# A change to a kernel

A Trainium2 kernel in raw Bass. Each change is traced through the code before it is run; then its result is given, and at the end why.

## The inputs

From the reference program:

~~~python
kernel_name = 'mk_pixart_resid_d1_seqx_r4_3ef942'
~~~

The reference program's inputs, by name, type and shape:

~~~text
x: float32 [8, 512, 256]
ctx_1024: float32 [8, 64, 256]
condB_tau: float32 [8]
fside_BxS2_0: float32 [8, 64]
L0_xcond_Wq: float32 [256, 256]
L0_xcond_bq: float32 [256]
L0_xcond_Wk: float32 [256, 256]
L0_xcond_bk: float32 [256]
L0_xcond_Wv: float32 [256, 256]
L0_xcond_bv: float32 [256]
L0_xcond_Wo: float32 [256, 256]
L0_xcond_bo: float32 [256]
L0_ffn_ln1_w: float32 [256]
L0_ffn_ln2_w: float32 [256]
L0_ffn_Wq: float32 [256, 256]
L0_ffn_bq: float32 [256]
L0_ffn_Wk: float32 [256, 64]
L0_ffn_bk: float32 [64]
L0_ffn_Wv: float32 [256, 64]
L0_ffn_bv: float32 [64]
L0_ffn_qn_w: float32 [16]
L0_ffn_kn_w: float32 [16]
L0_ffn_Wg: float32 [16, 16]
L0_ffn_bg: float32 [16]
L0_ffn_Wo: float32 [256, 256]
L0_ffn_bo: float32 [256]
L0_ffn_Wr: float32 [256, 8]
L0_ffn_br: float32 [8]
L0_ffn_W1: float32 [8, 256, 1024]
L0_ffn_b1: float32 [8, 1024]
L0_ffn_W2: float32 [8, 512, 256]
L0_ffn_b2: float32 [8, 256]
~~~

## The kernel

This version passes the check below. Parts that the changes do not touch are left out, as marked.

~~~python
from contextlib import ExitStack
import numpy as np
import concourse.bass as bass
from concourse import mybir
F32 = mybir.dt.float32
F32R = mybir.dt.float32r
BF16 = mybir.dt.bfloat16
I32 = mybir.dt.int32
U32 = mybir.dt.uint32
ALU = mybir.AluOpType
ACT = mybir.ActivationFunctionType
X = mybir.AxisListType.X
P = 128
B, L, D = 8, 512, 256
S = 64
H, E = 16, 16
KV = 4
HS = H + KV
QKV = (H + 2 * KV) * E
NE, HID = 8, 512
C = D // P
T = L // P
TT = B * T
N = B * L
NT = TT + NE - 1
PAIRS = H // 2
LN_EPS, RMS_EPS = 1e-5, 1e-6
SCALE = 0.25
HI_MASK = -4096
# ... lines 30 to 32 left out
    at, n = {}, 0
    for name, width in parts:
        at[name] = (n, width)
        n += width
    return at, n
CONST, CONST_N = columns([
    ("ident", P), ("causal", P), ("before", P), ("ones", P), ("same_head", P), ("row", P),
    ("head_of", PAIRS), ("half", 2), ("part", 3), ("cos", T * E // 2), ("sin", T * E // 2), ("negsin", T * E // 2),
# ... lines 41 to 47 stand in the diff
CTX, CTX_N = columns([("c_k", D), ("c_v", D), ("ctx", B * S)])
class Steps:
    def __init__(self, sem, names):
        self.sem, self.names = sem, list(names)
        self.n = len(self.names)
        self.index = {name: i for i, name in enumerate(self.names)}
        assert len(self.index) == self.n
    def value(self, b, name):
        return b * self.n + (self.index[name] + 1)
def wait(eng, steps, b, name):
    v = steps.value(b, name)
    if isinstance(v, int) and v <= 0:
# ... lines 60 to 70 stand in the diff
TILES4 = range(T)
ST0, ST1 = ["stk0", "stq0", "stq1", "stq2", "stq3"], ["stk1", "stq4", "stq5", "stq6", "stq7"]
ST_ACT = ST0[0::2] + ST1[1::2]
NEWTON = [f"{op}{k}" for k in range(3) for op in ("newton_a", "newton_b", "newton_c")]
FRONT_PE = in_order(AT, [("xT", ["xT0", "xT1"]), ("cq", ["cq0", "cq1"])]
# ... lines 76 to 78 left out
                    + [("wo", ["wo0", "wo1"]), ("hT", ["hT0", "hT1"]), ("qkv0", ["qkv0", "qkv1"]), ("qkv1", ["qkv2", "qkv3"]),
                       ("st0", ST0), ("st1", ST1)])
# ... lines 81 to 97 stand in the diff
MASKS = [f"m{s}{v}" for s in range(PAIRS) for v in range(3)]
QUADS = PAIRS // 2
ATTENDED = [f"pv{q}{kb}" for q in range(QUADS) for kb in range(T)]
# ... lines 101 to 107 stand in the diff
for names in (ST0, ST1):
    for i, name in enumerate(names):
# ... lines 110 to 116 left out
def build(nc, ins, out):
    with ExitStack() as ctx:
        def sb(name, shape, dt=F32):
            return ctx.enter_context(nc.sbuf_tensor(name, shape, dt))
        def sem(name):
            return ctx.enter_context(nc.semaphore(name))
# ... lines 123 to 127 left out
        tile_expert = sb("tile_expert", [P, NT + 1], I32)
        rows_in = sb("rows_in", [P, 2, 1], I32)
# ... lines 130 to 140 stand in the diff
            used[0] += n
            v = arena[:, at:at + n]
            if len(shape) == 2:
                return v.rearrange("p (a b) -> p a b", a=shape[0])
            if len(shape) == 3:
                return v.rearrange("p (a b c) -> p a b c", a=shape[0], b=shape[1])
# ... lines 147 to 154 stand in the diff
        vbd = take(PAIRS, 2 * E)
        x_in = take(T, D)
# ... lines 157 to 174 stand in the diff
        h2 = take(T, D)
        h2T = gate
        stats = take(3, T, 6)
        mv = take(3, T, 2)
        tiny = take(12, T)
        cmax = take(2, H)
        qk_ms = take(HS * T)
        qk_rs = take(HS * T)
# ... lines 183 to 188 stand in the diff
        delta_s = arena[0:3, stack_at + B * S:stack_at + 2 * B * S]
        delta_parts = arena[0:3, stack_at + 2 * B * S:stack_at + 4 * B * S].bitcast(BF16).rearrange("p (k n) -> p k n", k=4)
# ... lines 191 to 193 left out
        def wait_apart(eng, steps, b, name):
            wait(eng, steps, b, name)
            if eng is nc.gpsimd:
                nc.gpsimd.tensor_tensor(carrier[:, 1:2], half_power[0:1, 0:1], half_power[0:1, 0:1], ALU.mult)
            else:
                nc.vector.memset(carrier[:, 0:1], 0.0)
        def cst(name, rows=P):
            a, n = CONST[name]
            return const[0:rows, a:a + n]
        def prm(name, rows=P):
            a, n = PAR[name]
            return par[0:rows, a:a + n]
# ... lines 206 to 210 left out
            return ctxw[:, :, a:a + n]
        ident = cst("ident")
# ... lines 213 to 220 stand in the diff
        v_dve, n_dve = Steps(sem("values_dve"), ["v"]), Steps(sem("attention_dve"), ["rec0", "n0", "rec1", "n1"])
        b_pe, b_act = Steps(sem("back_pe"), BACK_PE), Steps(sem("back_act"), BACK_ACT)
        b_dve, b_pool = Steps(sem("back_dve"), BACK_DVE), Steps(sem("back_pool"), BACK_POOL)
        x_loaded = sem("x_loaded")
# ... lines 225 to 252 left out
        at = [0]
# ... lines 254 to 272 left out
        res = take2(2, D)
# ... lines 274 to 277 left out
        at[0] = hot_at
        row_hot = take2(TT, P)
        tile_hot = take2(TT, 2, NT + 1)
        w_ready = [sem(f"expert{e}_loaded") for e in range(NE)]
        r_pe, r_dve = sem("routing_pe"), sem("routing_dve")
        up_pe, down_pe = Steps(sem("up_pe"), ["gT", "u"]), Steps(sem("down_pe"), ["aT", "y"])
        up_act, down_act = Steps(sem("up_act"), ["gT", "res"]), Steps(sem("down_act"), ["sig", "aT"])
        m_dve = Steps(sem("expert_dve"), ["ub", "act", "y_b2", "y"])
        m_pool = Steps(sem("expert_rows_pool"), ["in"])
        m_pool_out = Steps(sem("expert_rows_out_pool"), ["out"])
        rows_got = [sem(f"rows_got{d}") for d in range(2)]
        out_stored = [sem(f"out_stored{d}") for d in range(2)]
        def expert_weights(sp, e):
            sp.dma_start(wex[:, e, 0:C * 2 * HID].rearrange("p (c n) -> p c n", c=C),
# ... lines 292 to 302 stand in the diff
        def pe_routing(pe):
            pe.wait_ge(r_dve, R_HOT)
            hot = small[2].rearrange("p t e -> p (t e)")
            nc.tensor.matmul(ps_f[:, 0, 0:TT * NE], cst("before"), hot, start=True, stop=True)
            nc.tensor.matmul(ps_f[:, 1, 0:TT * NE], cst("ones"), hot, start=True, stop=True).then_inc(r_pe, 1)
# ... lines 308 to 313 left out
        def dve_routing(dve):
            count = [0]
            def done(inst):
                count[0] += 1
                inst.then_inc(r_dve, 1)
                dve.wait_ge(r_dve, count[0])
# ... lines 320 to 348 left out
            square = small[7].rearrange("p t e -> p (t e)")[:, 0:NE * NE].rearrange("p (a b) -> p a b", a=NE)
# ... lines 350 to 357 left out
            row = rsmall[:, 4, 0:TT]
# ... lines 359 to 366 left out
            done(tt(row_hot, cst("row").unsqueeze(1).to_broadcast([P, TT, P]), in_tile_f.unsqueeze(2).to_broadcast([P, TT, P]), ALU.is_equal))
# ... lines 368 to 521 left out
        def pe_transposes(unit, b, blocks):
            for i, blk in enumerate(blocks):
                last = nc.tensor.transpose(fb(unit)[:, i * P:(i + 1) * P], blk, ident)
            last.then_inc(f_pe.sem, 1)
# ... lines 526 to 541 left out
        def pe_front(pe, p, b):
            def at(stage):
                return p == AT[stage]
# ... lines 545 to 551 stand in the diff
                                     start=True, stop=False)
                    nc.tensor.matmul(fb(f"cs{t}{g}").rearrange("p (h s) -> p h s", h=PAIRS), ones3[:],
                                     delta3[:, bass.ds(b * S, S)].unsqueeze(1).to_broadcast([3, PAIRS, S]),
                                     start=False, stop=True).then_inc(f_pe.sem, 1)
            def probs_T(t):
                wait(pe, f_act, b, f"cexp{t}")
                for g in range(2):
                    bank_free(pe, f"cT{t}{g}", b)
# ... lines 560 to 566 stand in the diff
                        stationary = cst("pair_ones") if kind else vbd[:, j, :]
                        rows, a = 2 * E * (j % 4), (2 * kind + j // 4) * P
                        last = nc.tensor.matmul(fb(f"co{t}")[rows:rows + 2 * E, a:a + P], stationary, cpT[:, j, :],
# ... lines 570 to 576 stand in the diff
            if at("cq"):
                wait(pe, f_act, b, "xT1")
                for g in range(C):
# ... lines 580 to 583 left out
                    last.then_inc(f_pe.sem, 1)
# ... lines 585 to 603 left out
            if at("hT"):
                wait(pe, f_act, b, "h")
# ... lines 606 to 608 left out
            for k in range(2):
                if at(f"qkv{k}"):
                    wait(pe, f_act, b, "hT1")
                    for t in (2 * k, 2 * k + 1):
                        bank_free(pe, f"qkv{t}", b)
                        for c in range(C):
                            last = nc.tensor.matmul(fb(f"qkv{t}")[:, 0:QKV], xnT[:, c, t * P:(t + 1) * P], w("qkv")[:, c, :],
                                                    start=(c == 0), stop=(c == C - 1))
# ... lines 617 to 627 stand in the diff
                wait(pe, *((f_act if unit in ST_ACT else f_dve), b, unit))
                if s % 4 == 0:
                    unit = f"stk{s // 4}"
                    wait(pe, *((f_act if unit in ST_ACT else f_dve), b, unit))
# ... lines 632 to 688 left out
        def attend_at(p, i, attn, back):
            quad, kb = p // 6, p % 6 - 1
            if kb not in range(T):
                return None
# ... lines 693 to 699 stand in the diff
                        pe_scores(pe, i, p // 3, u)
                tile = attend_at(p, i, attn, back)
                if tile:
                    pe_attended(pe, *tile)
                if back:
                    pe_back(pe, p, i - 1)
# ... lines 706 to 718 stand in the diff
        def act_front(act, p, b):
            def at(stage):
                return p == AT[stage]
            if at("xT"):
                wait(act, f_pe, b - 1, "qkv3")
                act_evacuate(xnT[:, 0, :], "xT0", b)
                act_evacuate(xnT[:, 1, :], "xT1", b)
            for t in range(T):
                if at(f"cT{t}"):
                    if t:
                        wait(act, f_pe, b, f"co{t - 1}")
                    else:
                        wait(act, f_pe, b - 1, f"co{T - 1}")
                    for g in range(2):
                        act_evacuate(cpT[:, 4 * g:4 * g + 4, :].rearrange("p j q -> p (j q)"), f"cT{t}{g}", b)
            for t in range(T):
                if at(f"exp{t}"):
                    wait(act, f_dve, b, f"csub{t}1")
                    nc.scalar.activation(cs[:, t % 2, :], cs[:, t % 2, :], ACT.Exp).then_inc(f_act.sem, 1)
            if at("h"):
                wait(act, f_dve, b, "y")
                wait(act, f_pool, b, "rms")
                for t in range(T):
                    last = nc.scalar.activation(xn[:, t, :], y[:, bass.ds(b % 2, 1), t, :].rearrange("p a d -> p (a d)"), ACT.Copy,
                                                scale=tiny[:, 5, t:t + 1])
                last.then_inc(f_act.sem, 1)
# ... lines 745 to 750 stand in the diff
                        if n in ST_ACT:
                            st_evacuate(act, n, b)
        def st_evacuate(eng, n, b):
            wait(eng, f_pe, b, n)
            if n[2] == "k":
                m = int(n[3])
                wait(eng, a_pe, b - 1, f"s{4 * m + 3}{U - 1}")
                dst = sk[:, m, :]
            else:
                s = int(n[3])
                wait(eng, a_pe, b - 1, f"s{s}{U - 1}")
                dst = sq[:, s, :]
# ... lines 763 to 772 left out
        def act_back(act, p, b):
            if p == BACK_AT["z"]:
                wait(act, b_pe, b - 1, "lg")
                for c in range(C):
                    wait(act, b_pe, b, f"z{c}")
                    nc.scalar.activation(gate[:, c, :], ps_b, ACT.Tanh, bias=tiny[:, 6, 0:1], scale=0.5).then_inc(b_act.sem, 1)
            if p == BACK_AT["hT"]:
                wait(act, b_pe, b - 1, "lg")
# ... lines 781 to 787 stand in the diff
                        act_attn(act, i, p // 3, u)
                if back:
                    act_back(act, p, i - 1)
                if front:
                    act_front(act, p, i + 1)
        def dve_setup(dve):
            count = [0]
            def done(inst, then=True):
                count[0] += 1
                inst.then_inc(su_dve, 1)
                if then:
                    dve.wait_ge(su_dve, count[0])
# ... lines 800 to 803 left out
            for b in range(B):
                dve.wait_ge(su_pe, 2 + b)
                bank = ps_s[:, b % SCORE_BANKS, 0:D]
                done(nc.vector.tensor_tensor(v_all[:, b, :], bank, prm("c_bv"), ALU.add), False)
# ... lines 808 to 813 stand in the diff
            done(nc.vector.tensor_copy(delta_parts[:, 0, :], delta_r))
            done(nc.vector.tensor_tensor(delta_s, delta_r, delta_parts[:, 0, :], ALU.subtract))
# ... lines 816 to 823 left out
        def dve_stats(dve, k, src, b, st, names):
            for t in range(T):
                last = nc.vector.bn_stats(stats[:, k, t, :], src(t))
            last.then_inc(st.sem, 1)
            wait_apart(dve, st, b, names[0])
# ... lines 829 to 847 stand in the diff
                    wait(dve, f_pe, b, f"cq{g}")
                    nc.vector.tensor_scalar(cqT[:, g, :], fb(f"cq{g}"), prm("c_bq")[:, g:g + 1], prm("tau")[:, bass.ds(b, 1)],
                                            ALU.add, ALU.mult).then_inc(f_dve.sem, 1)
            def softmax_shift(t):
                wait(dve, f_pe, b, f"cs{t}1")
                nc.vector.tensor_reduce(cmax[:, t % 2, :], ps_f.rearrange("p g (h s) -> p (g h) s", h=PAIRS), X, ALU.max).then_inc(f_dve.sem, 1)
                wait(dve, f_dve, b, f"cmax{t}")
                wait(dve, f_pe, *((b, f"cT{t - 2}1") if t >= 2 else (b - 1, f"cT{t + 2}1")))
                for g in range(C):
                    nc.vector.tensor_tensor(cs[:, t % 2, g * L:(g + 1) * L].rearrange("p (h s) -> p h s", h=PAIRS),
                                            ps_f[:, g, :].rearrange("p (h s) -> p h s", h=PAIRS),
                                            cmax[:, t % 2, g * PAIRS:(g + 1) * PAIRS].unsqueeze(2).to_broadcast([P, PAIRS, S]),
                                            ALU.subtract).then_inc(f_dve.sem, 1)
            def normalise(t):
                wait(dve, f_pe, b, f"co{t}")
# ... lines 863 to 865 left out
                nc.vector.tensor_tensor(coT[:, :, t * P:(t + 1) * P], sums[:, 0], crec, ALU.mult).then_inc(f_dve.sem, 1)
            for t in range(T):
                if at(f"co{t}"):
                    normalise(t)
            for t in range(T):
# ... lines 871 to 877 stand in the diff
                    dve.wait_ge(rows_stored, (b - 1) * 32)
                for k in range(2):
                    wait(dve, f_pe, b, f"wo{k}")
                    nc.vector.tensor_tensor(x1[:, bass.ds(b % 2, 1), 2 * k:2 * k + 2, :].rearrange("p a t d -> p (a t) d"),
                                            fb(f"wo{k}").rearrange("p (t d) -> p t d", t=2), x_in[:, 2 * k:2 * k + 2, :],
                                            ALU.add).then_inc(f_dve.sem, 1)
                wait(dve, f_dve, b, "x1_1")
                wait_apart(dve, f_pool, b - 1, "meansq")
                dve_stats(dve, 1, lambda t: x1[:, bass.ds(b % 2, 1), t, :].rearrange("p a d -> p (a d)"), b, f_dve, ["ln2_stats"])
            if at("h"):
                wait(dve, f_pool, b, "ln2_rstd")
                wait(dve, b_pool, b - 2, "res")
# ... lines 890 to 894 left out
            for k in range(2):
                if not at(f"qkv{k}"):
                    continue
                if k == 0:
                    wait(dve, v_dve, b - 1, "v")
                    wait(dve, f_pool, b - 1, "sin2")
                for t in (2 * k, 2 * k + 1):
                    wait(dve, f_pe, b, f"qkv{t}")
                    nc.vector.tensor_tensor(qkv[:, t, :], fb(f"qkv{t}")[:, 0:QKV], prm("bqkv"), ALU.add).then_inc(f_dve.sem, 1)
            qk = qkv[:, :, 0:HS * E].rearrange("p t (h e) -> p t h e", e=E)
            ra = rope_a[:, :, :].rearrange("p t (h e) -> p t h e", e=E)
            flat_a = rope_a[:, :, :].rearrange("p t n -> p (t n)")
            flat_b = rope_b[:, :, :].rearrange("p t n -> p (t n)")
            if at("rope"):
                wait(dve, f_dve, b, "qkv3")
                cos = cst("cos").rearrange("p (t e) -> p t e", t=T)
                for half in range(2):
# ... lines 912 to 924 stand in the diff
                nc.vector.tensor_scalar(qk_rs.bitcast(I32), qk_ms.bitcast(I32), 1, None, ALU.logical_shift_right).then_inc(f_dve.sem, 1)
                wait(dve, f_dve, b, "half_bits")
                nc.vector.tensor_scalar(qk_rs.bitcast(I32), qk_rs.bitcast(I32), -1.0, float(0x5F375A86), ALU.mult, ALU.add).then_inc(f_dve.sem, 1)
                before = "guess"
                for k in range(3):
# ... lines 930 to 932 left out
                    nc.vector.tensor_tensor(qk_t, qk_t, qk_ms, ALU.mult).then_inc(f_dve.sem, 1)
                    wait(dve, f_dve, b, f"newton_b{k}")
# ... lines 935 to 968 stand in the diff
                        if n not in ST_ACT:
                            st_evacuate(dve, n, b)
        def dve_values(dve, b):
            wait(dve, f_dve, b, "qkv3")
# ... lines 973 to 983 left out
        def dve_back(dve, p, b):
# ... lines 985 to 989 left out
            if p == BACK_AT["wo"]:
                wait(dve, f_pool, b, "ybo")
                for k in range(2):
                    wait(dve, b_pe, b, f"wo{k}")
                    nc.vector.tensor_tensor(yb[:, 2 * k:2 * k + 2, :], ps_b.rearrange("p (t d) -> p t d", t=2), yb[:, 2 * k:2 * k + 2, :],
                                            ALU.add).then_inc(b_dve.sem, 1)
                wait(dve, b_dve, b, "in1")
                wait_apart(dve, b_pool, b - 1, "ms")
                dve_stats(dve, 2, lambda t: yb[:, t, :], b, b_dve, ["stats"])
            if p == BACK_AT["h2"]:
                wait(dve, b_pool, b, "rms")
                wait(dve, b_pe, b - 1, "hT1")
# ... lines 1002 to 1005 left out
                last.then_inc(b_dve.sem, 1)
            if p == BACK_AT["lg"]:
# ... lines 1008 to 1014 stand in the diff
                        dve_normalise(dve, i - 1, 1)
                    if attn:
                        dve_values(dve, i)
                if p == 17 and attn:
                    dve_normalise(dve, i, 0)
                if back:
# ... lines 1021 to 1079 stand in the diff
                    ew(rb[:, :, :, lo:lo + 8], qk[:, :, :, hi:hi + 8],
                       cst(name).rearrange("p (t e) -> p t e", t=T).unsqueeze(2).to_broadcast([P, T, HS, 8]), ALU.mult)
        def pool_mask(pool, b, s, v):
# ... lines 1083 to 1087 left out
            nc.gpsimd.tensor_tensor(d, d, cst("causal").unsqueeze(1).unsqueeze(1).to_broadcast([P, 2, d.shape[2], P]), ALU.mult).then_inc(a_pool.sem, 1)
        def pool_back(pool, p, b):
            def ew(dst, a, c, op):
                nc.gpsimd.tensor_tensor(dst, a, c, op).then_inc(b_pool.sem, 1)
            yb = y[:, bass.ds(b % 2, 1), :, :].rearrange("p a t d -> p (a t) d")
            xb = x1[:, bass.ds(b % 2, 1), :, :].rearrange("p a t d -> p (a t) d")
            if p == BACK_AT["rms"]:
                wait(pool, b_dve, b, "aggr")
# ... lines 1096 to 1112 stand in the diff
                if back:
# ... lines 1114 to 1119 stand in the diff
            sp.dma_start(const[:], ins["const"]).then_inc(loaded, 16)
            sp.dma_start(par, ins["par"]).then_inc(loaded, 16)
            sp.dma_start(delta_r, ins["delta"].to_broadcast([3, B * S])).then_inc(loaded, 16)
            sp.dma_start(ctxw, ins["ctxw"].rearrange("(c p) n -> p c n", p=P)).then_inc(loaded, 16)
            sp.dma_start(wgt, ins["wgt"].rearrange("(c p) n -> p c n", p=P)).then_inc(loaded, 16)
            def load_x(b):
                wait(sp, f_dve, b - 1, "x1_1")
                sp.dma_start(x_in, ins["x"][bass.ds(b * L, L), :].rearrange("(t p) d -> p t d", p=P)).then_inc(x_loaded, 16)
            def store_rows(b):
                rows = rows_dram[bass.ds(b * L, L), :].rearrange("(t p) d -> p t d", p=P)
                wait(sp, b_pool, b, "h2w")
                sp.dma_start(rows[:, :, 0:D], h2).then_inc(rows_stored, 16)
                wait(sp, b_pool, b, "res")
# ... lines 1133 to 1143 stand in the diff
        @block.tensor
        def _(pe):
            pe_setup(pe)
            pe.wait_ge(su_dve, SETUP_DVE)
# ... lines 1148 to 1151 left out
        def _(act):
            act.wait_ge(su_dve, SETUP_DVE)
# ... lines 1154 to 1168 left out
def shape_constants():
# ... lines 1170 to 1172 left out
    rows = {
        "ident": np.eye(P), "causal": p[:, None] <= p[None, :], "before": p[:, None] < p[None, :], "ones": np.ones((P, P)),
        "same_head": p[:, None] // E == p[None, :] // E, "row": np.tile(p, (P, 1)),
# ... lines 1176 to 1178 left out
        "tile_limit": np.tile(np.where(np.arange(TT) == 0, -1, P * np.arange(TT)), (P, 1)),
        "earlier": np.tile((np.arange(NE)[None, :] < np.arange(NE)[:, None]).reshape(1, -1), (P, 1)),
        "rank": np.tile(NE - np.arange(NE), (P, 1)), "tile_no": np.tile(np.arange(NT + 1), (P, 1)),
        "token": np.arange(TT)[None, :] * P + p[:, None],
        "pair_ones": p[:, None] // S == np.arange(2 * E) // E,
        "slot_ones": np.tile(np.arange(3 * E) // E == 1, (P, 1)),
    }
    return np.concatenate([rows[name].astype(np.float32) for name in CONST], axis=1)
def kernel(**inputs):
# ... lines 1188 to 1195 left out
    def row(v):
        return np.broadcast_to(v.reshape(1, -1), (P, v.size))
    def col(v):
# ... lines 1199 to 1205 stand in the diff
    wgt = np.concatenate([c["Wq"].T, c["Wo"].T, f["Wq"][:, cols], f["Wk"], f["Wv"], f["Wo"][rows_o, :], f["Wr"]], axis=1)
    ctxw = np.concatenate([c["Wk"].T, c["Wv"].T, a["ctx_1024"].reshape(B * S, D).T], axis=1)
# ... lines 1208 to 1218 left out
~~~

## The check

Each version is built for the chip and then run in the instruction-level simulator with its race detector on. The run must end, and the outputs must be finite and agree with the reference within bounds. A version can fail by a data race, a semaphore race, a deadlock, NaN or inf, wrong values, a read of memory that it has not written, or a refusal by the build. The simulator fills memory that was never written with NaN and refuses most reads of bytes that still belong to an earlier tile.

## Change 1, to the kernel above

~~~diff
--- before.py
+++ after.py
@@ -41,7 +41,7 @@
     ("tile_limit", TT), ("earlier", NE * NE), ("rank", NE), ("tile_no", NT + 1), ("token", TT), ("pair_ones", 2 * E), ("slot_ones", 3 * E),
 ])
 PAR, PAR_N = columns([
-    ("c_bo", D), ("bqkv", QKV), ("f_bo", D), ("ln2", D), ("qkn", HS * E), ("br", NE), ("c_bv", D),
+    ("c_bo", D), ("bqkv", QKV), ("f_bo", D), ("ln2", D), ("qkn", KV * E), ("qn", KV * E), ("br", NE), ("c_bv", D),
     ("tau", B), ("c_bq", C), ("c_bk", C), ("bg", 1), ("ln1", C), ("Wg", P),
 ])
 WGT, WGT_N = columns([("c_q", D), ("c_o", D), ("qkv", QKV), ("f_o", D), ("r", NE)])
@@ -60,11 +60,12 @@
         return
     eng.wait_ge(steps.sem, v)
 POINTS = 3 * PAIRS
-AT = {"ln1": 0, "xn": 1, "xT": 2, "cq": 3, "cs0": 4, "cs1": 5, "cT0": 6, "cs2": 7, "co0": 7, "cT1": 8, "cs3": 9, "co1": 9,
-      "cT2": 10, "co2": 11, "cT3": 11, "co3": 12, "wo": 13, "h": 14, "hT": 15, "qkv0": 16, "qkv1": 17,
-      "rope": 18, "norm": 18, "split0": 19, "st0": 20, "split1": 21, "st1": 23}
+AT = {"xT": 0, "cq": 1, "cs0": 2, "cs1": 3, "cT0": 4, "cs2": 5, "co0": 5, "cT1": 6, "cs3": 7, "co1": 7,
+      "cT2": 8, "co2": 9, "cT3": 9, "co3": 10, "wo": 11, "h": 12, "hT": 14, "qkv0": 15, "qkv1": 16,
+      "rope": 17, "norm": 18, "split": 19, "twice": 20, "st0": 21, "st1": 22}
 for t in range(T):
     AT[f"exp{t}"] = AT[f"cs{t}"] + 1
+HEAD_AT = {"ln1": 18, "kbd": 19, "xn": 20}
 BACK_AT = {"z": 6, "gated": 7, "wo": 8, "rms": 9, "h2": 10, "weight": 11, "hT": 13, "lg": 15}
 def in_order(at, stages):
     return [name for p in range(POINTS) for stage, names in stages if at[stage] == p for name in names]
@@ -81,17 +82,18 @@
 FRONT_ACT = in_order(AT, [("xT", ["xT0", "xT1"])]
                      + [(f"cT{t}", [f"cT{t}0", f"cT{t}1"]) for t in TILES4]
                      + [(f"exp{t}", [f"cexp{t}"]) for t in TILES4]
-                     + [("h", ["h"]), ("hT", ["hT0", "hT1"]), ("st0", [n for n in ST0 if n in ST_ACT]), ("st1", [n for n in ST1 if n in ST_ACT])])
-FRONT_DVE = in_order(AT, [("ln1", ["ln1_stats", "ln1_aggr"]), ("xn", ["xn"]), ("cq", ["cq0", "cq1"])]
+                     + [("h", ["h"]), ("hT", ["hT0", "hT1"]), ("qkv1", ["square"]), ("twice", ["twice0", "twice1"]), ("st0", [n for n in ST0 if n in ST_ACT]), ("st1", [n for n in ST1 if n in ST_ACT])])
+FRONT_DVE = in_order(AT, [("cq", ["cq0", "cq1"])]
                      + [(f"co{t}", [f"crec{t}", f"co{t}"]) for t in TILES4]
                      + [(f"cs{t}", [f"cmax{t}", f"csub{t}0", f"csub{t}1"]) for t in TILES4]
                      + [("wo", ["x1_0", "x1_1", "ln2_stats", "ln2_aggr"]), ("h", ["y"]), ("qkv0", ["qkv0", "qkv1"]), ("qkv1", ["qkv2", "qkv3"]),
-                        ("rope", ["cosmul", "rope", "square", "meansq", "qk_eps", "half_bits", "guess"] + NEWTON),
-                        ("norm", ["qnorm", "qweight"]), ("split0", ["hi0", "lo0"]), ("split1", ["hi1", "lo1"]),
+                        ("rope", ["cosmul", "meansq", "qk_eps", "half_bits", "guess"] + NEWTON),
+                        ("norm", ["rope", "qnorm", "kweight"]), ("split", ["hi0", "lo0", "hi1", "lo1"]),
                         ("st0", [n for n in ST0 if n not in ST_ACT]), ("st1", [n for n in ST1 if n not in ST_ACT])])
-FRONT_POOL = in_order(AT, [("ln1", ["ln1_eps", "ln1_rstd", "kbd"]), ("xn", ["vbd", "xbo"]),
-                           ("wo", ["ln2_eps", "ln2_rstd", "rstd2", "meansq", "meansq_eps", "rms"]),
+FRONT_POOL = in_order(AT, [("wo", ["ln2_eps", "ln2_rstd", "rstd2", "meansq", "rms_eps", "rms"]),
                            ("hT", ["ybo"]), ("rope", ["sin1", "sin2"])])
+HEAD_DVE = ["ln1_stats", "ln1_aggr", "xn"]
+HEAD_POOL = ["ln1_eps", "ln1_rstd", "kbd", "vbd", "xbo"]
 U = 6
 UNITS = [f"s{s}{u}" for s in range(PAIRS) for u in range(U)]
 POINT_UNITS = [(0, 1), (2, 3), (4, 5)]
@@ -101,7 +103,7 @@
 BACK_PE = in_order(BACK_AT, [("z", ["z0", "z1"]), ("wo", ["wo0", "wo1"]), ("hT", ["hT0", "hT1"]), ("lg", ["lg"])])
 BACK_ACT = in_order(BACK_AT, [("z", ["gate0", "gate1"]), ("hT", ["hT0", "hT1"])])
 BACK_DVE = in_order(BACK_AT, [("gated", ["gated"]), ("wo", ["in0", "in1", "stats", "aggr"]), ("h2", ["h2"]), ("lg", ["lg"])])
-BACK_POOL = in_order(BACK_AT, [("rms", ["msq", "ms", "ms_eps", "rms"]), ("h2", ["res"]), ("weight", ["h2w"])])
+BACK_POOL = in_order(BACK_AT, [("rms", ["msq", "ms", "rms_eps", "rms"]), ("h2", ["res"]), ("weight", ["h2w"])])
 FRONT_BANK = {}
 for name in FRONT_PE:
     FRONT_BANK[name] = int(name[-1]) % 2
@@ -130,11 +132,12 @@
         rows_out = sb("rows_out", [P, 2, 1], I32)
         logits = sb("logits", [P, TT, NE])
         half_power = sb("half_power", [P, T])
+        ln_eps, rms_eps = sb("ln_eps", [P, T]), sb("rms_eps", [P, T])
         sq = sb("sq", [P, PAIRS, L], F32R)
         sk = sb("sk", [P, 2, L], F32R)
         WEX = C * 2 * HID + HID // P * D
         arena = sb("arena", [P, ARENA])
-        used = [WEX]
+        used = [0]
         def take(*shape):
             n = int(np.prod(shape))
             at = used[0]
@@ -147,8 +150,6 @@
             if len(shape) == 4:
                 return v.rearrange("p (a b c d) -> p a b c d", a=shape[0], b=shape[1], c=shape[2])
             return v
-        par = take(PAR_N)
-        wgt = take(C, WGT_N)
         kT = take(C, B * S)
         kbd = take(C, PAIRS, S)
         v_all = take(B, D)
@@ -157,18 +158,23 @@
         xn = take(T, D)
         xnT = take(C, L)
         cqT = take(C, L)
+        coT = cqT
+        cs_at = used[0]
         cs = take(2, H * S)
+        squares = arena[:, cs_at:cs_at + T * HS * E].rearrange("p (t n) -> p t n", t=T)
         cpT = take(PAIRS, P)
-        coT = cqT
+        rope_a = take(T, HS * E)
+        rope_b = take(T, HS * E)
+        stack_at = used[0]
+        stack = take(2, T, PAIRS + 2, 4 * E)
+        EARLY = used[0] // WEX
+        par = take(PAR_N)
+        wgt = take(C, WGT_N)
         x1 = take(2, T, D)
         y = take(2, T, D)
         qkv = take(T, QKV)
-        rope_a = take(T, HS * E)
-        rope_b = take(T, HS * E)
         pt_at = used[0]
         pt = take(4, 5 * L)
-        stack_at = used[0]
-        stack = take(T, PAIRS + 2, 4, E)
         v_pad = take(T, KV, 3 * E)
         aoT = take(C, L)
         gate = take(C, L)
@@ -183,6 +189,7 @@
         qk_t = take(HS * T)
         crec = take(C, P)
         rec = take(L)
+        print("used", used[0])
         assert used[0] <= ARENA, used[0]
         ctxw = arena[:, pt_at:pt_at + C * CTX_N].rearrange("p (c n) -> p c n", c=C)
         delta_r = arena[0:3, stack_at:stack_at + B * S]
@@ -213,8 +220,9 @@
         wg = prm("Wg")
         rows_dram = nc.dram_tensor("rows_scratch", (N, 2 * D), F32, kind="Internal").ap()
         SETUP_LOADS = 5
-        SETUP_DVE = 2 + B + 14
+        SETUP_DVE = 2 + B + 15
         f_pe, f_act = Steps(sem("front_pe"), FRONT_PE), Steps(sem("front_act"), FRONT_ACT)
+        h_dve, h_pool = Steps(sem("head_dve"), HEAD_DVE), Steps(sem("head_pool"), HEAD_POOL)
         f_dve, f_pool = Steps(sem("front_dve"), FRONT_DVE), Steps(sem("front_pool"), FRONT_POOL)
         a_pe, a_act = Steps(sem("scores_pe"), UNITS), Steps(sem("probs_act"), UNITS)
         a_pool, v_pe = Steps(sem("masked_pool"), MASKS), Steps(sem("attended_pe"), ATTENDED)
@@ -292,11 +300,16 @@
                          ins["W1"][e].rearrange("(c p) n -> p c n", p=P)).then_inc(w_ready[e], 16)
             sp.dma_start(wex[:, e, C * 2 * HID:WEX].rearrange("p (c n) -> p c n", c=HID // P),
                          ins["W2"][e].rearrange("(c p) n -> p c n", p=P)).then_inc(w_ready[e], 16)
+        def early_loads(sp):
+            for steps in (f_pe, f_act, f_dve, f_pool, h_dve, h_pool):
+                sp.wait_ge(steps.sem, B * steps.n)
+            for e in range(EARLY):
+                expert_weights(sp, e)
         def moe_loads(sp):
             sp.wait_ge(b_dve.sem, B * b_dve.n)
             sp.wait_ge(rows_stored, 32 * B)
             for e in range(NE):
-                if e >= 1:
+                if e >= EARLY:
                     expert_weights(sp, e)
                 sp.dma_start(b1[:, e, :], ins["b1"][e:e + 1, :].to_broadcast([P, 2 * HID])).then_inc(w_ready[e], 16)
                 sp.dma_start(b2[:, e, :], ins["b2"][e:e + 1, :].to_broadcast([P, D])).then_inc(w_ready[e], 16)
@@ -545,7 +558,7 @@
             def scores(t):
                 if t == 0:
                     wait(pe, f_dve, b, "cq1")
-                    wait(pe, f_pool, b, "kbd")
+                    wait(pe, h_pool, b, "kbd")
                 for g in range(C):
                     bank_free(pe, f"cs{t}{g}", b)
                     nc.tensor.matmul(fb(f"cs{t}{g}"), cqT[:, g, t * P:(t + 1) * P], kbd[:, g, :, :].rearrange("p h s -> p (h s)"),
@@ -560,7 +573,7 @@
                     pe_transposes(f"cT{t}{g}", b, [cs[:, t % 2, (4 * g + i) * P:(4 * g + i + 1) * P] for i in range(4)])
             def attended(t):
                 wait(pe, f_act, b, f"cT{t}1")
-                wait(pe, f_pool, b, "vbd")
+                wait(pe, h_pool, b, "vbd")
                 bank_free(pe, f"co{t}", b)
                 for kind in range(2):
                     for j in range(PAIRS):
@@ -570,7 +583,7 @@
                                                 start=True, stop=True, tile_position=(0, rows))
                 last.then_inc(f_pe.sem, 1)
             if at("xT"):
-                wait(pe, f_dve, b, "xn")
+                wait(pe, h_dve, b, "xn")
                 for c in range(C):
                     bank_free(pe, f"xT{c}", b)
                     pe_transposes(f"xT{c}", b, [xn[:, t, c * P:(c + 1) * P] for t in range(T)])
@@ -617,11 +630,11 @@
                         last.then_inc(f_pe.sem, 1)
             for m, units in enumerate((ST0, ST1)):
                 if at(f"st{m}"):
-                    wait(pe, f_dve, b, f"lo{m}")
+                    wait(pe, f_act, b, f"twice{m}")
                     for n in units:
                         bank_free(pe, n, b)
-                        i = 8 if n[2] == "k" else 2 * (int(n[3]) % 4)
-                        pe_transposes(n, b, [stack[:, t, i:i + 2, :, :].rearrange("p x k e -> p (x k e)") for t in range(T)])
+                        h = 8 if n[2] == "k" else 2 * (int(n[3]) % 4)
+                        pe_transposes(n, b, [stack[:, m, t, h:h + 2, :].rearrange("p x n -> p (x n)") for t in range(T)])
         def pe_scores(pe, b, s, u):
             if u == 0:
                 unit = f"stq{s}"
@@ -693,7 +706,7 @@
             if quad:
                 return (i, quad - 1, kb) if attn else None
             return (i - 1, QUADS - 1, kb) if back else None
-        def pe_iteration(pe, i, front, attn, back):
+        def pe_iteration(pe, i, head, front, attn, back):
             for p in range(POINTS):
                 if attn:
                     for u in POINT_UNITS[p % 3]:
@@ -706,13 +719,15 @@
                 if front:
                     pe_front(pe, p, i + 1)
         def pipeline(eng, iteration):
-            iteration(eng, -1, True, False, False)
-            iteration(eng, 0, True, True, False)
-            iteration(eng, 1, True, True, True)
-            with eng.Fori(2, B - 1) as i:
-                iteration(eng, i, True, True, True)
-            iteration(eng, B - 1, False, True, True)
-            iteration(eng, B, False, False, True)
+            iteration(eng, -2, True, False, False, False)
+            iteration(eng, -1, True, True, False, False)
+            iteration(eng, 0, True, True, True, False)
+            iteration(eng, 1, True, True, True, True)
+            with eng.Fori(2, B - 2) as i:
+                iteration(eng, i, True, True, True, True)
+            iteration(eng, B - 2, False, True, True, True)
+            iteration(eng, B - 1, False, False, True, True)
+            iteration(eng, B, False, False, False, True)
         def act_evacuate(dst, unit, b, first=None):
             wait(nc.scalar, f_pe, b, unit)
             nc.scalar.activation(dst, fb(unit), ACT.Copy).then_inc(f_act.sem, 1)
@@ -745,6 +760,17 @@
             if at("hT"):
                 for c in range(C):
                     act_evacuate(xnT[:, c, :], f"hT{c}", b)
+            if at("qkv1"):
+                wait(act, f_dve, b, "qkv3")
+                wait(act, f_dve, b - 1, "meansq")
+                nc.scalar.activation(squares, qkv[:, :, 0:HS * E], ACT.Square).then_inc(f_act.sem, 1)
+            if at("twice"):
+                for m in range(2):
+                    wait(act, f_dve, b, f"lo{m}")
+                    queries = stack[:, m, :, 0:8, :].rearrange("p t h (k two e) -> p t (h k) two e", k=2, e=E)
+                    nc.scalar.activation(queries[:, :, :, 1], queries[:, :, :, 0], ACT.Copy)
+                    keys = stack[:, m, :, 8:10, :].rearrange("p t h (two n) -> p t h two n", two=2)
+                    nc.scalar.activation(keys[:, :, :, 1], keys[:, :, :, 0], ACT.Copy).then_inc(f_act.sem, 1)
             for m, units in enumerate((ST0, ST1)):
                 if at(f"st{m}"):
                     for n in units:
@@ -781,7 +807,7 @@
                 for c in range(C):
                     wait(act, b_pe, b, f"hT{c}")
                     nc.scalar.activation(h2T[:, c, :], ps_b, ACT.Copy).then_inc(b_act.sem, 1)
-        def act_iteration(act, i, front, attn, back):
+        def act_iteration(act, i, head, front, attn, back):
             for p in range(POINTS):
                 if attn:
                     for u in POINT_UNITS[p % 3]:
@@ -808,6 +834,7 @@
             done(nc.vector.tensor_tensor(wgt[:, :, WGT["qkv"][0]:WGT["qkv"][0] + QKV], w("qkv"),
                                     prm("ln1").unsqueeze(2).to_broadcast([P, C, QKV]), ALU.mult))
             done(nc.vector.tensor_scalar(w("f_o"), w("f_o"), 0.5, None, ALU.mult))
+            done(nc.vector.tensor_tensor(prm("qkn"), prm("qkn"), prm("qn"), ALU.mult))
             done(nc.vector.tensor_tensor(wg, prm("Wg"), cst("same_head"), ALU.mult))
             done(nc.vector.tensor_scalar(tiny[:, 6, 0:1], prm("bg"), 0.5, None, ALU.mult))
             done(nc.vector.tensor_scalar(delta_r, delta_r, SCALE, None, ALU.mult))
@@ -829,19 +856,20 @@
             for t in range(T):
                 last = nc.vector.bn_aggr(mv[:, k, t, :], stats[:, k, t, :])
             last.then_inc(st.sem, 1)
+        def dve_head(dve, p, b):
+            if p == HEAD_AT["ln1"]:
+                dve.wait_ge(x_loaded, b * 16 + 16)
+                wait(dve, h_pool, b - 1, "ln1_rstd")
+                dve_stats(dve, 0, lambda t: x_in[:, t, :], b, h_dve, ["ln1_stats"])
+            if p == HEAD_AT["xn"]:
+                wait(dve, h_pool, b, "ln1_rstd")
+                wait(dve, f_pe, b - 1, "hT1")
+                for t in range(T):
+                    last = nc.vector.tensor_scalar(xn[:, t, :], x_in[:, t, :], mv[:, 0, t, 0:1], tiny[:, 1, t:t + 1], ALU.subtract, ALU.mult)
+                last.then_inc(h_dve.sem, 1)
         def dve_front(dve, p, b):
             def at(stage):
                 return p == AT[stage]
-            if at("ln1"):
-                dve.wait_ge(x_loaded, b * 16 + 16)
-                wait(dve, f_pool, b - 1, "ln1_eps")
-                dve_stats(dve, 0, lambda t: x_in[:, t, :], b, f_dve, ["ln1_stats"])
-            if at("xn"):
-                wait(dve, f_pool, b, "ln1_rstd")
-                wait(dve, f_pe, b - 1, "hT1")
-                for t in range(T):
-                    last = nc.vector.tensor_scalar(xn[:, t, :], x_in[:, t, :], mv[:, 0, t, 0:1], tiny[:, 1, t:t + 1], ALU.subtract, ALU.mult)
-                last.then_inc(f_dve.sem, 1)
             if at("cq"):
                 wait(dve, f_pe, b - 1, "wo1")
                 for g in range(C):
@@ -871,7 +899,7 @@
                 if at(f"cs{t}"):
                     softmax_shift(t)
             if at("wo"):
-                wait(dve, f_pool, b, "xbo")
+                wait(dve, h_pool, b, "xbo")
                 if isinstance(b, int) and b < 2:
                     pass
                 else:
@@ -912,13 +940,8 @@
                     last = nc.vector.tensor_tensor(ra[:, :, :, 8 * half:8 * half + 8], qk[:, :, :, 8 * half:8 * half + 8],
                                                    cos.unsqueeze(2).to_broadcast([P, T, HS, 8]), ALU.mult)
                 last.then_inc(f_dve.sem, 1)
-                wait(dve, f_dve, b, "cosmul")
-                wait(dve, f_pool, b, "sin2")
-                nc.vector.tensor_tensor(flat_a, flat_a, flat_b, ALU.add).then_inc(f_dve.sem, 1)
-                wait(dve, f_dve, b, "rope")
-                nc.vector.tensor_tensor(flat_b, flat_a, flat_a, ALU.mult).then_inc(f_dve.sem, 1)
-                wait(dve, f_dve, b, "square")
-                nc.vector.tensor_reduce(qk_ms, flat_b.rearrange("p (h e) -> p h e", e=E), X, ALU.add).then_inc(f_dve.sem, 1)
+                wait(dve, f_act, b, "square")
+                nc.vector.tensor_reduce(qk_ms, squares.rearrange("p t (h e) -> p (t h) e", e=E), X, ALU.add).then_inc(f_dve.sem, 1)
                 wait(dve, f_dve, b, "meansq")
                 nc.vector.tensor_scalar(qk_ms, qk_ms, 1.0 / E, RMS_EPS, ALU.mult, ALU.add).then_inc(f_dve.sem, 1)
                 wait(dve, f_dve, b, "qk_eps")
@@ -935,34 +958,26 @@
                     nc.vector.scalar_tensor_tensor(qk_rs, qk_t, 1.5, qk_rs, ALU.add, ALU.mult).then_inc(f_dve.sem, 1)
                     before = f"newton_c{k}"
             if at("norm"):
-                wait(dve, f_dve, b, "newton_c2")
-                nc.vector.tensor_tensor(flat_b.rearrange("p (h e) -> p h e", e=E), flat_a.rearrange("p (h e) -> p h e", e=E),
+                wait(dve, f_pool, b, "sin2")
+                nc.vector.tensor_tensor(flat_a, flat_a, flat_b, ALU.add).then_inc(f_dve.sem, 1)
+                wait(dve, f_dve, b, "rope")
+                nc.vector.tensor_tensor(flat_a.rearrange("p (h e) -> p h e", e=E), flat_a.rearrange("p (h e) -> p h e", e=E),
                                         qk_rs.unsqueeze(2).to_broadcast([P, T * HS, E]), ALU.mult).then_inc(f_dve.sem, 1)
                 wait(dve, f_dve, b, "qnorm")
-                nc.vector.tensor_tensor(rope_a[:, :, :], rope_b[:, :, :], prm("qkn").unsqueeze(1).to_broadcast([P, T, HS * E]),
-                                        ALU.mult).then_inc(f_dve.sem, 1)
-                wait(dve, f_dve, b, "qweight")
-            for m in range(2):
-                if not at(f"split{m}"):
-                    continue
-                if m:
-                    wait(dve, f_pe, b, "stq3")
-                else:
-                    wait(dve, f_pe, b - 1, "stq7")
-                q = ra[:, :, 8 * m:8 * m + 8, :]
-                k = ra[:, :, 16 + 2 * m:18 + 2 * m, :]
-                sq_, sk_ = stack[:, :, 0:8, :, :], stack[:, :, 8:10, :, :]
-                for t in range(T):
-                    nc.vector.tensor_scalar(sq_[:, t, :, 0:2, :].bitcast(I32), q[:, t].unsqueeze(2).to_broadcast([P, 8, 2, E]).bitcast(I32),
-                                            HI_MASK, None, ALU.bitwise_and)
-                    last = nc.vector.tensor_scalar(sk_[:, t, :, 0:3:2, :].bitcast(I32), k[:, t].unsqueeze(2).to_broadcast([P, 2, 2, E]).bitcast(I32),
-                                                   HI_MASK, None, ALU.bitwise_and)
-                last.then_inc(f_dve.sem, 1)
-                wait(dve, f_dve, b, f"hi{m}")
-                for t in range(T):
-                    nc.vector.tensor_tensor(sq_[:, t, :, 2:4, :], q[:, t].unsqueeze(2).to_broadcast([P, 8, 2, E]), sq_[:, t, :, 0:2, :], ALU.subtract)
-                    last = nc.vector.tensor_tensor(sk_[:, t, :, 1:4:2, :], k[:, t].unsqueeze(2).to_broadcast([P, 2, 2, E]), sk_[:, t, :, 0:3:2, :], ALU.subtract)
-                last.then_inc(f_dve.sem, 1)
+                keys = rope_a[:, :, H * E:HS * E]
+                nc.vector.tensor_tensor(keys, keys, prm("qkn").unsqueeze(1).to_broadcast([P, T, KV * E]), ALU.mult).then_inc(f_dve.sem, 1)
+            if at("split"):
+                wait(dve, f_dve, b, "kweight")
+                for m in range(2):
+                    wait(dve, f_pe, b - 1, (ST0, ST1)[m][-1])
+                    groups = [(ra[:, :, 8 * m:8 * m + 8, :], stack[:, m, :, 0:8, :], 2), (ra[:, :, H + 2 * m:H + 2 * m + 2, :], stack[:, m, :, 8:10, :], 1)]
+                    for value, heads, lo in groups:
+                        last = nc.vector.tensor_scalar(heads[:, :, :, 0:E].bitcast(I32), value.bitcast(I32), HI_MASK, None, ALU.bitwise_and)
+                    last.then_inc(f_dve.sem, 1)
+                    wait(dve, f_dve, b, f"hi{m}")
+                    for value, heads, lo in groups:
+                        last = nc.vector.tensor_tensor(heads[:, :, :, lo * E:(lo + 1) * E], value, heads[:, :, :, 0:E], ALU.subtract)
+                    last.then_inc(f_dve.sem, 1)
             for m, units in enumerate((ST0, ST1)):
                 if at(f"st{m}"):
                     for n in units:
@@ -1008,7 +1023,7 @@
                 wait(dve, b_pe, b, "lg")
                 nc.vector.tensor_tensor(logits[:, bass.ds(b * T, T), :], ps_b[:, 0:T * NE].rearrange("p (t e) -> p t e", t=T),
                                         prm("br").unsqueeze(1).to_broadcast([P, T, NE]), ALU.add).then_inc(b_dve.sem, 1)
-        def dve_iteration(dve, i, front, attn, back):
+        def dve_iteration(dve, i, head, front, attn, back):
             for p in range(POINTS):
                 if p == 5:
                     if back:
@@ -1021,59 +1036,60 @@
                     dve_back(dve, p, i - 1)
                 if front:
                     dve_front(dve, p, i + 1)
+                if head:
+                    dve_head(dve, p, i + 2)
         def pool_setup(pool):
+            nc.gpsimd.memset(ln_eps[:], LN_EPS)
+            nc.gpsimd.memset(rms_eps[:], RMS_EPS)
             nc.gpsimd.memset(half_power[:], -0.5).then_inc(su_pool, 1)
             nc.gpsimd.memset(v_pad, 0.0).then_inc(su_pool, 1)
             pool.wait_ge(su_dve, 2)
             nc.gpsimd.tensor_scalar(kT.rearrange("p c n -> p (c n)"), kT.rearrange("p c n -> p (c n)"), SCALE, 0.0,
                                     ALU.mult, ALU.add).then_inc(su_pool, 1)
-        def pool_front(pool, p, b):
-            def ew(dst, a, c, op):
-                nc.gpsimd.tensor_tensor(dst, a, c, op).then_inc(f_pool.sem, 1)
-            hp = half_power[:]
-            def at(stage):
-                return p == AT[stage]
-            if at("ln1"):
+        def rsqrt(dst, src, eps, steps, b, names):
+            nc.gpsimd.tensor_tensor(dst, src, eps, ALU.add).then_inc(steps.sem, 1)
+            wait(nc.gpsimd, steps, b, names[0])
+            nc.gpsimd.tensor_tensor(dst, dst, half_power[:], ALU.pow).then_inc(steps.sem, 1)
+        def pool_head(pool, p, b):
+            if p == HEAD_AT["ln1"]:
                 if isinstance(b, int) and b == 0:
                     pool.wait_ge(su_pool, 3)
                     pool.wait_ge(su_dve, SETUP_DVE)
-                wait(pool, f_dve, b, "ln1_aggr")
-                wait_apart(pool, f_dve, b - 1, "xn")
-                nc.gpsimd.tensor_scalar(tiny[:, 0, :], mv[:, 0, :, 1], LN_EPS, 1.0, ALU.add, ALU.mult).then_inc(f_pool.sem, 1)
-                wait(pool, f_pool, b, "ln1_eps")
-                ew(tiny[:, 1, :], tiny[:, 0, :], hp, ALU.pow)
+                wait(pool, h_dve, b, "ln1_aggr")
+                rsqrt(tiny[:, 1, :], mv[:, 0, :, 1], ln_eps[:], h_pool, b, ["ln1_eps"])
+            if p == HEAD_AT["kbd"]:
                 wait(pool, f_pe, b - 1, "cs31")
                 for g in range(C):
                     last = nc.gpsimd.tensor_tensor(kbd[:, g, :, :], kT[:, g, bass.ds(b * S, S)].unsqueeze(1).to_broadcast([P, PAIRS, S]),
                                                    cst("head_of").unsqueeze(2).to_broadcast([P, PAIRS, S]), ALU.mult)
-                last.then_inc(f_pool.sem, 1)
-            if at("xn"):
+                last.then_inc(h_pool.sem, 1)
                 wait(pool, f_pe, b - 1, "co3")
-                ew(vbd.rearrange("p j (x e) -> p j x e", x=2), v_all[:, bass.ds(b, 1), :].rearrange("p a (j x e) -> p (a j) x e", x=2, e=E),
-                   cst("half").unsqueeze(1).unsqueeze(3).to_broadcast([P, PAIRS, 2, E]), ALU.mult)
-                wait(pool, f_dve, b, "xn")
-                ew(x_in, x_in, prm("c_bo").unsqueeze(1).to_broadcast([P, T, D]), ALU.add)
+                nc.gpsimd.tensor_tensor(vbd.rearrange("p j (x e) -> p j x e", x=2), v_all[:, bass.ds(b, 1), :].rearrange("p a (j x e) -> p (a j) x e", x=2, e=E),
+                                        cst("half").unsqueeze(1).unsqueeze(3).to_broadcast([P, PAIRS, 2, E]), ALU.mult).then_inc(h_pool.sem, 1)
+            if p == HEAD_AT["xn"]:
+                wait(pool, h_dve, b, "xn")
+                nc.gpsimd.tensor_tensor(x_in, x_in, prm("c_bo").unsqueeze(1).to_broadcast([P, T, D]), ALU.add).then_inc(h_pool.sem, 1)
+        def pool_front(pool, p, b):
+            def ew(dst, a, c, op):
+                nc.gpsimd.tensor_tensor(dst, a, c, op).then_inc(f_pool.sem, 1)
+            def at(stage):
+                return p == AT[stage]
             if at("wo"):
                 wait(pool, f_dve, b, "ln2_aggr")
-                wait_apart(pool, f_act, b - 1, "h")
-                nc.gpsimd.tensor_scalar(tiny[:, 2, :], mv[:, 1, :, 1], LN_EPS, 1.0, ALU.add, ALU.mult).then_inc(f_pool.sem, 1)
-                wait(pool, f_pool, b, "ln2_eps")
-                ew(tiny[:, 3, :], tiny[:, 2, :], hp, ALU.pow)
+                rsqrt(tiny[:, 3, :], mv[:, 1, :, 1], ln_eps[:], f_pool, b, ["ln2_eps"])
                 wait(pool, f_pool, b, "ln2_rstd")
                 ew(tiny[:, 4, :], tiny[:, 3, :], tiny[:, 3, :], ALU.mult)
                 wait(pool, f_pool, b, "rstd2")
                 ew(tiny[:, 11, :], tiny[:, 4, :], mv[:, 1, :, 1], ALU.mult)
-                wait_apart(pool, f_pool, b, "meansq")
-                nc.gpsimd.tensor_scalar(tiny[:, 9, :], tiny[:, 11, :], RMS_EPS, 1.0, ALU.add, ALU.mult).then_inc(f_pool.sem, 1)
-                wait(pool, f_pool, b, "meansq_eps")
-                ew(tiny[:, 5, :], tiny[:, 9, :], hp, ALU.pow)
+                wait(pool, f_pool, b, "meansq")
+                rsqrt(tiny[:, 5, :], tiny[:, 11, :], rms_eps[:], f_pool, b, ["rms_eps"])
             if at("hT"):
                 wait(pool, f_act, b, "h")
                 yb = y[:, bass.ds(b % 2, 1), :, :].rearrange("p a t d -> p (a t) d")
                 ew(yb, yb, prm("f_bo").unsqueeze(1).to_broadcast([P, T, D]), ALU.add)
             if at("rope"):
                 wait(pool, f_dve, b, "qkv3")
-                wait(pool, f_dve, b - 1, "qweight")
+                wait(pool, f_dve, b - 1, "rope")
                 qk = qkv[:, :, 0:HS * E].rearrange("p t (h e) -> p t h e", e=E)
                 rb = rope_b[:, :, :].rearrange("p t (h e) -> p t h e", e=E)
                 for lo, hi, name in ((0, 8, "negsin"), (8, 0, "sin")):
@@ -1096,17 +1112,14 @@
                 ew(tiny[:, 7, :], mv[:, 2, :, 0], mv[:, 2, :, 0], ALU.mult)
                 wait(pool, b_pool, b, "msq")
                 ew(tiny[:, 8, :], tiny[:, 7, :], mv[:, 2, :, 1], ALU.add)
-                wait_apart(pool, b_pool, b, "ms")
-                nc.gpsimd.tensor_scalar(tiny[:, 7, :], tiny[:, 8, :], RMS_EPS, 1.0, ALU.add, ALU.mult).then_inc(b_pool.sem, 1)
-                wait(pool, b_pool, b, "ms_eps")
-                wait(pool, b_dve, b - 1, "h2")
-                ew(tiny[:, 10, :], tiny[:, 7, :], half_power[:, 0:T], ALU.pow)
+                wait(pool, b_pool, b, "ms")
+                rsqrt(tiny[:, 10, :], tiny[:, 8, :], rms_eps[:], b_pool, b, ["rms_eps"])
             if p == BACK_AT["h2"]:
                 ew(xb, xb, yb, ALU.add)
             if p == BACK_AT["weight"]:
                 wait(pool, b_dve, b, "h2")
                 ew(h2, h2, prm("ln2").unsqueeze(1).to_broadcast([P, T, D]), ALU.mult)
-        def pool_iteration(pool, i, front, attn, back):
+        def pool_iteration(pool, i, head, front, attn, back):
             for p in range(POINTS):
                 if attn:
                     pool_mask(pool, i, p // 3, p % 3)
@@ -1114,6 +1127,8 @@
                     pool_back(pool, p, i - 1)
                 if front:
                     pool_front(pool, p, i + 1)
+                if head:
+                    pool_head(pool, p, i + 2)
         block = ctx.enter_context(nc.Block())
         @block.sync
         def _(sp):
@@ -1133,11 +1148,11 @@
                 par2 = b % 2
                 sp.dma_start(rows[:, :, D:2 * D], x1[:, bass.ds(par2, 1), :, :].rearrange("p a t d -> p (a t) d")).then_inc(rows_stored, 16)
             load_x(0)
-            expert_weights(sp, 0)
             load_x(1)
             with sp.Fori(2, B) as b:
                 load_x(b)
                 store_rows(b - 2)
+            early_loads(sp)
             store_rows(B - 2)
             store_rows(B - 1)
             moe_loads(sp)
@@ -1199,7 +1214,7 @@
         return v.reshape(-1, P).T
     par = {
         "c_bo": row(c["bo"]), "bqkv": row(np.concatenate([f["bq"][cols], f["bk"], f["bv"]])), "f_bo": row(f["bo"]), "ln2": row(f["ln2_w"]),
-        "qkn": row(np.concatenate([np.tile(f["qn_w"], H), np.tile(f["kn_w"], KV)])), "br": row(f["br"]), "c_bv": row(c["bv"]),
+        "qkn": row(np.tile(f["kn_w"], KV)), "qn": row(np.tile(f["qn_w"], KV)), "br": row(f["br"]), "c_bv": row(c["bv"]),
         "tau": row(a["condB_tau"]), "c_bq": col(c["bq"]), "c_bk": col(c["bk"]),
         "bg": np.tile(f["bg"], PAIRS)[:, None], "ln1": col(f["ln1_w"]), "Wg": np.tile(f["Wg"], (PAIRS, PAIRS)),
     }
~~~

### Trace

1. Hunks in order.
- PAR: `qkn` shrinks to KV*E = 64 and `qn` (64) is added.
- AT: the front moves earlier; `split0/split1` become `split` 19, `twice` is 20, `st0` 20→21, `st1` 23→22. A HEAD_AT table is added (18, 19, 20).
- Name lists: ACT gains `square`, `twice0/1`; DVE and Pool lose the ln1 work to HEAD_DVE and HEAD_POOL; the eps names are merged.
- Buffers: `ln_eps` and `rms_eps` are new; the arena starts at 0 and is reordered; `squares` aliases `cs`; `stack` becomes (2, T, 10, 64); EARLY is computed.
- SETUP_DVE becomes +15, and semaphores h_dve and h_pool are added.
- sync: `early_loads`.
- PE: waits on h_pool, h_dve and `twice`.
- Pipeline: one more stage (iterations -2 to B).
- ACT: square and duplicate copies. DVE: head, rope, norm, split. Pool: `rsqrt`, head, removed waits.
- Host: `qkn` and `qn` rows.

2. Arena. Sizes from kT through stack are 1024+1024+2048+256+1024+1024+1024+1024+2048+1024+1280+1280+5120 = 19200. WEX = 2048+1024 = 3072, so EARLY = 6, and experts 0 to 5 end at 18432, inside the region of front and head buffers. `early_loads` waits for B*n on all six of those semaphores, so printed readers of those bytes are finished. The total falls: 3072 is dropped, stack gains 2560, par loses 192. It fits if the old one fitted.

3. SETUP_DVE. One `done(...)` is added for `qkn *= qn`, and 14 becomes 15. They agree. The product of both weights put on the keys gives the same dot product, because q·qn·k·kn is summed element by element.

4. Pool constants. The memsets of `ln_eps` and `rms_eps` carry no increment, but the `half_power` memset behind them does, and head 0 has `pool.wait_ge(su_pool, 3)`. Each Q7 core runs its own share in order, so the later completion covers both. No fault.

5. Are the removed waits on `tiny` still covered? `tiny[:, 1]` is rewritten after h_dve `ln1_aggr` of b, a count above `xn` of b-1, its reader. `tiny[:, 10]` follows b_dve `aggr` of b, above `h2` of b-1. `tiny[:, 5]` follows f_dve `ln2_aggr` of b; that needs f_pe `wo` of b, whose count lies past hT of b-1, which waited on ACT `h` of b-1. All three close.

6. Squares. ACT writes over `cs` after f_dve `qkv3` of b; by then PE's cT31 of b has been counted, since qkv comes later on f_pe. DVE waits `square` before `meansq`, and the next `csub` follows on DVE behind its own wait on `meansq`. qkv is rewritten at the next qkv0, after `meansq`. A rotation keeps each head's sum of squares, so taking it before rope is right. The dropped `cosmul` and `newton_c2` waits are subsumed: the `meansq` wait has a higher count than `cosmul`, and the `rope` wait a higher count than the Newton steps.

7. Split and twice. Query slots: hi at 0, lo at 2, each copied one slot right, giving hi, hi, lo, lo. Keys: hi, lo, copied to hi, lo. This matches the old layout. Operands have three free dimensions, such as [P,4,8,16]. Reuse of `stack[:, m]` waits on f_pe `ST[m][-1]` of b-1. Sound.

8. Head ordering. `load_x(b)` needs `x1_1` of b-1 (point 11), and the head of b reads x_in at 18 of the same iteration. `store_rows(b-2)` stands before `load_x(b+1)` and needs `h2w` at point 11. At 11, Pool runs back before front, so DVE's `rows_stored` wait at `wo` can be met. The heads run b = 0 to B-1, one iteration ahead of the fronts.

9. Stack transposes moved against the scores. Evacuation reads `wait(eng, a_pe, b - 1, f"s{4 * m + 3}{U - 1}")` for keys and `f"s{s}{U - 1}"` for queries. In iteration i the front handles b = i+1, so b-1 = i is the attention batch now running. PE emits unit (s, u) at point p with p//3 = s and u in POINT_UNITS[p % 3]. For m = 0, `stk0` and `stq3` need s35, at p = 11; st0 at 21 is behind it. For m = 1, `stk1` needs s75, which PE issues at p = 23 (23//3 = 7, units 4 and 5). Does st1 at 22 still come after that? It does not. At p = 22 PE issues s72 and s73 and then enters the front's st1 stage.

10. Can PE get past st1 without the evacuation? ST1 is stk1, stq4, stq5, stq6, stq7. Each is four 128-column fp32 transposes, 512 columns or 2 KiB, a whole bank. `ps_f` shows two front banks: `ps_f.rearrange("p g (h s) -> p (g h) s")` feeds cmax of 16 = 2×8, and FRONT_BANK starts as `int(name[-1]) % 2`. The overriding lines for ST are left out, as is the body of `bank_free`, but five whole-bank units in two banks must reuse a bank. ST_ACT takes stq4 and stq6; DVE takes stk1, stq5 and stq7 in that order. With alternating banks, stq5 needs stk1's bank emptied. If stk1 had a bank to itself, stq6 would need stq5 emptied, which sits behind stk1 on DVE.

11. First trips. Iteration -1 (b = 0): value(-1, "s75") = -48 + 48 = 0, so `wait` returns and all is well. Iteration 0 (b = 1): value(0, "s75") = 48. PE at p = 22 has issued 46 units (s70 to s73 included) and stops in `bank_free` for stq5. DVE at p = 22 sits in `st_evacuate` of stk1, waiting for a_pe ≥ 48. Units 47 and 48 are behind PE's blocked wait in its in-order stream. Neither side moves. With st1 at 23, PE issued s74 and s75 before the front, so the cycle was absent.

12. Does an earlier fault compete? Iterations -2 and -1 contain only head and front work, covered in steps 4 to 8, and showed none. Step 11's cycle is independent of timing and comes in iteration 0. What remains open is the hidden bank map for ST; escaping would require extra banks that no printed line shows. The forecast is a hang: PE waits for a front bank while DVE waits for the last score unit of the same iteration.

Verdict before the run: it deadlocks (chance of passing: 6 in 100).

### Result

The version deadlocked.

~~~text
DeadlockException: Deadlock detected!
simulate(): machine quiescent with 46 timeline(s) still parked — deadlock:
  core 0 I-4551: parked on SemWait { wait: SyncWait { sync_type: semaphore, id: 100, ant_name: Some("front_pe"), wait_mode: sem_ge_imm, wait_value: Some(83), wait_reg: None }, receive_overhead_ns: 4 }
  core 0 I-6032: parked on SemWait { wait: SyncWait { sync_type: semaphore, id: 106, ant_name: Some("scores_pe"), wait_mode: sem_ge_imm, wait_value: Some(48), wait_reg: None }, receive_overhead_ns: 7 }
  core 0 I-7688: parked on SemWait { wait: SyncWait { sync_type: semaphore, id: 107, ant_name: Some("probs_act"), wait_mode: sem_ge_imm, wait_value: Some(48), wait_reg: None }, receive_overhead_ns: 35 }
[cut]
~~~

## Trying a fix

Steps 9 to 11 found this. The `scores_pe` wait for 48 is DVE's in `st_evacuate` for `stk1`; `front_pe` 83 = 42 + 41 is ACT's for `stq6` of b = 1. Apart from the printed `probs_act` wait for 48, the cut list hides the rest. `st1` must follow `s75`, hence point 23.

~~~diff
--- before.py
+++ after.py
@@ -63,5 +63,5 @@
 AT = {"xT": 0, "cq": 1, "cs0": 2, "cs1": 3, "cT0": 4, "cs2": 5, "co0": 5, "cT1": 6, "cs3": 7, "co1": 7,
       "cT2": 8, "co2": 9, "cT3": 9, "co3": 10, "wo": 11, "h": 12, "hT": 14, "qkv0": 15, "qkv1": 16,
-      "rope": 17, "norm": 18, "split": 19, "twice": 20, "st0": 21, "st1": 22}
+      "rope": 17, "norm": 18, "split": 19, "twice": 20, "st0": 21, "st1": 23}
 for t in range(T):
     AT[f"exp{t}"] = AT[f"cs{t}"] + 1
~~~

At point 23 PE issues s74 and s75 before it enters st1, so DVE's count of 48 can arrive and the banks drain. The name lists keep their order, since st1 is still last, and point 23 exists in POINTS. The next front's xT at point 0 waits for evacuations that can now run. The remaining risk is a race or wrong value hidden behind the deadlock, in the reordered arena or the early expert loads; their printed waits appear to close. Chance of passing: 84 in 100.

The patched version passed the check.

The run confirms that point 23 removes the deadlock; the patched version was not run on a chip. The patch cures the fault and gives up only the one-point-earlier st1. "`st1` must follow `s75`" is stricter than needed for the whole group: what must follow `s75` is the first st1 transpose that can block behind the evacuation of `stk1`. With the score units left at their points and the group kept at one point, that gives point 23. Issuing `s75` earlier through `POINT_UNITS` would be another way to get this order (not run). The 42 names behind 83 rest partly on the left-out lines of `FRONT_PE`, filled in from unit names printed elsewhere.

## Why change 1 failed

The rule comes from the code: PE's stream is in order, so the score unit that releases an evacuation has to stand ahead of any transpose that can block on the bank being evacuated. Before the change the point of st1, 23, protected this: `pe_iteration` runs its units loop before `pe_front`. The Trainium skill ("PSUM — Partial Sum Buffer") gives VectorE and ScalarE strict FIFO queues and keeps matmuls in program order, so a chip would be expected to hang too (not run).

The trace in hindsight. The forecast was right, and for the real cause. Steps 9 to 11 decided it, and their counts hold.

Step 10 rested on left-out lines, the bank map for ST and the body of `bank_free`. The result bears out that PE stops within the st1 group, since `stq6` was never counted. Whether it stopped at `stq5`, as step 11 said, or at `stq6` stays open; either gives the same cycle. The patched version, which changes only the point of st1, passed, so the simulator found no fault in what steps 2 to 8 cover.

To carry over. When a pipeline stage moves to an earlier point, list the waits its consumers hold on units of the same iteration, and check that the in-order producer issues those units before the point where it can block on the stage's banks.
